# A change to a kernel

A Trainium2 kernel in Tile for eight cores. Each change is traced through the code before it is run; then its result is given, and at the end why.

## The inputs

From the reference program:

~~~python
kernel_name = 'mk_flamingo_gated_d1_seqx_r4_1186a5'
~~~

The reference program's inputs, by name, type and shape, before any split over the cores:

~~~text
x: bfloat16 [32, 256, 256]
ctx_2048: bfloat16 [32, 77, 512]
g_xattn: bfloat16 [1]
g_ffn: bfloat16 [1]
L0_xattn_Wq: bfloat16 [256, 1024]
L0_xattn_Wkv: bfloat16 [512, 2048]
L0_xattn_null_kv: bfloat16 [2, 64]
L0_xattn_Wout: bfloat16 [1024, 256]
L0_xattn_ln_scale: bfloat16 [256]
L0_xattn_ln_bias: bfloat16 [256]
L0_ffn_Wr: bfloat16 [256, 32]
L0_ffn_br: bfloat16 [32]
L0_ffn_Wg_s: bfloat16 [256, 128]
L0_ffn_bg_s: bfloat16 [128]
L0_ffn_Wu_s: bfloat16 [256, 128]
L0_ffn_bu_s: bfloat16 [128]
L0_ffn_Wd_s: bfloat16 [128, 256]
L0_ffn_bd_s: bfloat16 [256]
L0_ffn_Wg: bfloat16 [32, 256, 128]
L0_ffn_bg: bfloat16 [32, 128]
L0_ffn_Wu: bfloat16 [32, 256, 128]
L0_ffn_bu: bfloat16 [32, 128]
L0_ffn_Wd: bfloat16 [32, 128, 256]
L0_ffn_bd: bfloat16 [32, 256]
~~~

## The kernel

This version passes the check below.

~~~python
import concourse.bass as bass
import concourse.tile as tile
from concourse import mybir
from concourse.kernels.custom_comms.mesh import tile_mesh_allgather_device
BF = mybir.dt.bfloat16
F32 = mybir.dt.float32
ALU = mybir.AluOpType
ACTF = mybir.ActivationFunctionType
AX = mybir.AxisListType
def input_shard_spec():
    ax = ("core_a", "core_b", "hbm")
    return {"x": (ax, None, None), "ctx_2048": (ax, None, None)}
def kernel(tc, ins, outs):
    nc = tc.nc
    ins = {k: v[tuple(slice(None) for _ in v.shape)] for k, v in ins.items()}
    out = outs[0][:, :, :]
    NB, J = 4, 78
    with (
        tc.sbuf_pool(name="per", bufs=1) as per,
        tc.sbuf_pool(name="rot", bufs=2) as rot,
        tc.psum_pool(name="ps", bufs=1) as ps,
        tc.tile_pool(name="dr", bufs=1, space=bass.MemoryType.DRAM) as dr,
    ):
        pel = [None]
        def MM(*a, **k):
            r = nc.tensor.matmul(*a, **k)
            pel[0] = r.ins
            return r
        def TR(**k):
            r = nc.tensor.transpose(**k)
            pel[0] = r.ins
            return r
        class Rec:
            def __init__(self, eng):
                self.eng, self.ins = eng, None
            def __getattr__(self, name):
                f = getattr(self.eng, name)
                def run(*a, **k):
                    r = f(*a, **k)
                    self.ins = r.ins
                    return r
                return run
        dve = Rec(nc.vector)
        NBUF = {"w": 3, "a": 2, "x": 1, "y0": 1, "y1": 1}
        rings = {"w": [0, ["w"]], "a": [0, ["a", "y0", "a", "y1", "x"]]}
        marks = set()
        def P(ring, shape, dt, name):
            r = rings[ring]
            tag = r[1][r[0] % len(r[1])]
            r[0] += 1
            return ps.tile(shape, dt, tag=tag, bufs=NBUF[tag], name=name)
        def W(shape, dt=F32, name="w"):
            return P("w", shape, dt, name)
        def A(shape, dt=F32, name="a"):
            return P("a", shape, dt, name)
        cx = per.tile([77, 4, 512], BF, tag="cx", name="cx")
        cv = ins["ctx_2048"].rearrange("b m c -> m b c")
        nc.sync.dma_start(out=cx[:, :, 0:256], in_=cv[:, :, 0:256])
        nc.sync.dma_start(out=cx[:, :, 256:512], in_=cv[:, :, 256:512])
        nkt = per.tile([128, 1], BF, name="nkt")
        nkd = ins["L0_xattn_null_kv"].rearrange("t (d o) -> t d o", o=1)
        nc.scalar.dma_start(out=nkt[0:64, :], in_=nkd[0])
        nc.scalar.dma_start(out=nkt[64:128, :], in_=nkd[0])
        xs = per.tile([128, 8, 256], BF, name="xs")
        xv = ins["x"].rearrange("b (s p) d -> p (b s) d", p=128)
        wkv = per.tile([128, 4, 2048], BF, tag="wkv", name="wkv")
        wkv_d = ins["L0_xattn_Wkv"].rearrange("(k p) f -> p k f", p=128)
        nc.sync.dma_start(out=wkv[:, :, 0:256], in_=wkv_d[:, :, 0:256])
        nc.sync.dma_start(out=xs[:, 0:2], in_=xv[:, 0:2])
        nc.sync.dma_start(out=wkv[:, :, 256:512], in_=wkv_d[:, :, 256:512])
        nc.sync.dma_start(out=wkv[:, :, 512:1024], in_=wkv_d[:, :, 512:1024])
        nc.sync.dma_start(out=xs[:, 2:8], in_=xv[:, 2:8])
        wq = per.tile([128, 2, 1024], BF, name="wq")
        nc.sync.dma_start(out=wq[:], in_=ins["L0_xattn_Wq"].rearrange("(k p) f -> p k f", p=128))
        V = per.tile([J, NB, 16, 65], BF, name="V")
        nc.gpsimd.memset(V[:, :, :, 64:65], 1.0)
        nvd = ins["L0_xattn_null_kv"][1:2, :].unsqueeze(1).to_broadcast([1, 64, 64])
        nc.sync.dma_start(out=wkv[:, :, 1024:1536], in_=wkv_d[:, :, 1024:1536])
        nc.sync.dma_start(out=wkv[:, :, 1536:2048], in_=wkv_d[:, :, 1536:2048])
        nc.sync.dma_start(out=V[77:78, :, :, 0:64].rearrange("p b h d -> p (b h) d"), in_=nvd)
        wo = per.tile([128, 8, 256], BF, name="wo")
        nc.sync.dma_start(out=wo[:], in_=ins["L0_xattn_Wout"].rearrange("(k p) f -> p k f", p=128))
        gg = per.tile([128, 2], BF, name="gg")
        nc.sync.dma_start(out=gg[:, 0:1], in_=ins["g_xattn"].unsqueeze(0).to_broadcast([128, 1]))
        nc.sync.dma_start(out=gg[:, 1:2], in_=ins["g_ffn"].unsqueeze(0).to_broadcast([128, 1]))
        lsb = per.tile([128, 2, 256], BF, name="lsb")
        nc.sync.dma_start(out=lsb[:, 0, :], in_=ins["L0_xattn_ln_scale"].unsqueeze(0).to_broadcast([128, 256]))
        nc.sync.dma_start(out=lsb[:, 1, :], in_=ins["L0_xattn_ln_bias"].unsqueeze(0).to_broadcast([128, 256]))
        brb = per.tile([128, 32], BF, name="brb")
        nc.sync.dma_start(out=brb[:], in_=ins["L0_ffn_br"].unsqueeze(0).to_broadcast([128, 32]))
        wr = per.tile([128, 2, 32], BF, name="wr")
        nc.sync.dma_start(out=wr[:], in_=ins["L0_ffn_Wr"].rearrange("(p k) e -> p k e", k=2))
        bias_n = per.tile([66, 128], BF, name="bias_n")
        nc.sync.dma_start(out=bias_n[0:32, :], in_=ins["L0_ffn_bg"])
        nc.sync.dma_start(out=bias_n[32:33, :], in_=ins["L0_ffn_bg_s"].unsqueeze(0))
        nc.sync.dma_start(out=bias_n[33:65, :], in_=ins["L0_ffn_bu"])
        nc.sync.dma_start(out=bias_n[65:66, :], in_=ins["L0_ffn_bu_s"].unsqueeze(0))
        wg = per.tile([128, 33, 2, 128], BF, name="wg")
        wu = per.tile([128, 33, 2, 128], BF, name="wu")
        wd = per.tile([128, 33, 256], BF, name="wd")
        nc.sync.dma_start(out=wg[:, 32], in_=ins["L0_ffn_Wg_s"].rearrange("(p k) i -> p k i", k=2))
        nc.sync.dma_start(out=wu[:, 32], in_=ins["L0_ffn_Wu_s"].rearrange("(p k) i -> p k i", k=2))
        nc.sync.dma_start(out=wd[:, 32], in_=ins["L0_ffn_Wd_s"])
        bda = per.tile([33, 256], BF, name="bda")
        nc.sync.dma_start(out=bda[0:32, :], in_=ins["L0_ffn_bd"])
        nc.sync.dma_start(out=bda[32:33, :], in_=ins["L0_ffn_bd_s"].unsqueeze(0))
        for s in range(0, 32, 8):
            nc.sync.dma_start(out=wg[:, s:s + 8], in_=ins["L0_ffn_Wg"][s:s + 8].rearrange("e (p k) i -> p e k i", k=2))
            nc.sync.dma_start(out=wu[:, s:s + 8], in_=ins["L0_ffn_Wu"][s:s + 8].rearrange("e (p k) i -> p e k i", k=2))
            nc.sync.dma_start(out=wd[:, s:s + 8], in_=ins["L0_ffn_Wd"][s:s + 8].rearrange("e i h -> i e h"))
        zero = per.tile([128, 512], BF, name="zero")
        dve.memset(zero[:], 0.0)
        warm = W([128, 512], name="warm")
        for _ in range(8):
            MM(warm[:], lhsT=zero[:, 0:128], rhs=zero[:], start=True, stop=True)
        ident = per.tile([128, 128], BF, name="ident")
        dve.memset(ident[:], 0.0)
        nc.gpsimd.affine_select(out=ident[:], in_=ident[:], compare_op=ALU.not_equal, fill=1.0,
                                base=0, pattern=[[-1, 128]], channel_multiplier=1)
        mhalf = per.tile([128, 2], F32, name="mhalf")
        dve.memset(mhalf[:], -0.5)
        wT = per.tile([33, 1024], BF, name="wT")
        wdram = dr.tile([32, 1024], BF, name="wdram")
        xnT = per.tile([128, 2, 1024], BF, name="xnT")
        x1 = per.tile([128, 8, 256], F32, name="x1")
        cT = per.tile([128, 4, NB * 77], BF, name="cT")
        kT = per.tile([128, 8, NB, J], BF, name="kT")
        sel = per.tile([128, 8, J], BF, name="sel")
        mwide = per.tile([128, 8, 128], BF, name="mwide")
        bgu = per.tile([128, 66], F32, name="bgu")
        bgh = per.tile([128, 33], F32, name="bgh")
        tg = per.tile([128, 2], F32, name="tg")
        ls2 = per.tile([128, 256], F32, name="ls2")
        lb2 = per.tile([128, 256], F32, name="lb2")
        dve.memset(sel[:], 0.0)
        dve.memset(mwide[:], 0.0)
        dve.memset(wT[32:33, :], 1.0)
        def const1():
            for base in (0, -64):
                nc.gpsimd.affine_select(out=sel[:], in_=sel[:], compare_op=ALU.not_equal, fill=-1.0,
                                        base=base, pattern=[[-1, 8], [0, J]], channel_multiplier=1)
        def const2():
            nc.scalar.activation(out=tg[:], in_=gg[:], func=ACTF.Tanh)
            dve.tensor_scalar(out=ls2[:], in0=lsb[:, 0, :], scalar1=tg[:, 0:1], scalar2=None, op0=ALU.mult)
            dve.tensor_scalar(out=lb2[:], in0=lsb[:, 1, :], scalar1=tg[:, 0:1], scalar2=None, op0=ALU.mult)
        def biasT():
            pb = A([128, 66], BF, name="pb")
            TR(out=pb[:], in_=bias_n[:], identity=ident[0:66, 0:66])
            dve.tensor_copy(out=bgu[:], in_=pb[:])
            dve.tensor_scalar(out=bgh[:], in0=pb[:, 0:33], scalar1=0.5, scalar2=None, op0=ALU.mult)
        pows = [None]
        def ln_stats(src, n, eps, tag):
            st = rot.tile([128, n, 6], F32, tag=tag + "st", name="st")
            mv = rot.tile([128, n, 2], F32, tag=tag + "mv", name="mv", bufs=4)
            rs = rot.tile([128, n], F32, tag=tag + "rs", name="rs", bufs=4)
            for i, s in enumerate(src):
                dve.bn_stats(out=st[:, i, :], in_=s)
                dve.bn_aggr(out=mv[:, i, :], in_=st[:, i, :])
            nc.gpsimd.tensor_scalar(out=rs[:], in0=mv[:, :, 1], scalar1=float(eps), scalar2=None, op0=ALU.add)
            pows[0] = nc.gpsimd.tensor_tensor(out=rs[:], in0=rs[:], in1=mhalf[:, 0:n], op=ALU.pow)
            return mv, rs
        def ln1_stats(b):
            with tc.issue_after(dve.ins):
                ln1_stats_(b)
        def ln1_stats_(b):
            mv, rs = ln_stats([xs[:, 2 * b + i, :] for i in range(2)], 2, 1e-5, "l1")
            xn = rot.tile([128, 2, 256], BF, tag="xn", name="xn", bufs=4)
            for i in range(2):
                dve.tensor_scalar(out=xn[:, i, :], in0=xs[:, 2 * b + i, :], scalar1=mv[:, i, 0:1],
                                        scalar2=rs[:, i:i + 1], op0=ALU.subtract, op1=ALU.mult)
            xns[b] = xn
        xns = {}
        def ln1(b):
            xn = xns[b]
            pt = W([128, 2, 256], BF, name="pt")
            with tc.issue_after(pel[0]):
                for i in range(2):
                    for k in range(2):
                        TR(out=pt[:, k, i * 128:(i + 1) * 128], in_=xn[:, i, k * 128:(k + 1) * 128],
                           identity=ident[:])
            dve.tensor_copy(out=xnT[:, :, b * 256:(b + 1) * 256], in_=pt[:])
        def ctxT():
            dve.tensor_copy(out=kT[:, :, :, 77], in_=nkt[:].unsqueeze(2).to_broadcast([128, 8, NB]))
            for kk in range(2):
                pc = W([128, 2, NB, 78], BF, name="pc")
                for k in range(2):
                    for b in range(NB):
                        c0 = (2 * kk + k) * 128
                        TR(out=pc[:, k, b, 0:77], in_=cx[:, b, c0:c0 + 128], identity=ident[0:77, 0:77])
                nc.scalar.copy(out=cT[:, 2 * kk:2 * kk + 2].rearrange("p k (b j) -> p (k b) j", j=77),
                               in_=pc[:, :, :, 0:77].rearrange("p k b j -> p (k b) j"))
        def kproj(m):
            pk = W([128, NB, 77], name="pk")
            for k in range(4):
                mm = MM(pk[:].rearrange("p b j -> p (b j)"), lhsT=wkv[:, k, m * 128:(m + 1) * 128],
                                 rhs=cT[:, k], start=k == 0, stop=k == 3)
            nc.scalar.copy(out=kT[:, m, :, 0:77], in_=pk[:])
            return mm
        def vproj0(hh):
            pv = W([77, 512], name="pv")
            for k in range(4):
                MM(pv[:], lhsT=cT[:, k, 0:77], rhs=wkv[:, k, 1024 + hh * 512:1024 + (hh + 1) * 512],
                                 start=k == 0, stop=k == 3)
            nc.scalar.copy(out=V[0:77, 0, hh * 8:(hh + 1) * 8, 0:64], in_=pv[:].rearrange("p (h d) -> p h d", h=8))
        def vproj(c, hh):
            r0, nr = c * 128, (128, 103)[c]
            pv = W([128, 512], name="pv")
            for k in range(4):
                MM(pv[0:nr, :], lhsT=cT[:, k, 77 + r0:77 + r0 + nr],
                                 rhs=wkv[:, k, 1024 + hh * 512:1024 + (hh + 1) * 512], start=k == 0, stop=k == 3)
            vs = rot.tile([128, 512], BF, tag="vs", name="vs")
            nc.scalar.copy(out=vs[0:nr, :], in_=pv[0:nr, :])
            for b in range(1, 4):
                lo, hi = max(r0, (b - 1) * 77), min(r0 + nr, b * 77)
                if lo < hi:
                    nc.sync.dma_start(out=V[lo - (b - 1) * 77:hi - (b - 1) * 77, b, hh * 8:(hh + 1) * 8, 0:64],
                                      in_=vs[lo - r0:hi - r0, :].rearrange("p (h d) -> p h d", h=8))
        qTs = {}
        def qproj(b, j):
            if j == 0:
                qTs[b] = rot.tile([128, 8, 256], BF, tag="qT", name="qT", bufs=3)
            pq = A([128, 2, 256], name="pq")
            for i in range(2):
                m = 2 * j + i
                for k in range(2):
                    MM(pq[:, i, :], lhsT=wq[:, k, m * 128:(m + 1) * 128],
                                     rhs=xnT[:, k, b * 256:(b + 1) * 256], start=k == 0, stop=k == 1)
            nc.scalar.mul(out=qTs[b][:, 2 * j:2 * j + 2, :], in_=pq[:], mul=0.125)
        def attn(b):
            for j in range(4):
                qproj(b, j)
                yield
            qT = qTs[b]
            mT = rot.tile([128, 256], BF, tag="mT", name="mT")
            for tt in range(2):
                t = 2 * b + tt
                for q in range(2):
                    ss = [A([128, 4, J], name="s%d" % o) for o in range(2)]
                    for i in range(4):
                        p = 4 * q + i
                        for o in range(2):
                            MM(ss[o][:, i, :], lhsT=qT[64 * o:64 * o + 64, p, tt * 128:(tt + 1) * 128],
                                             rhs=kT[64 * o:64 * o + 64, p, b, :], start=True, stop=True)
                    for o in range(2):
                        dve.reduce_max(out=mwide[:, t, 64 * o + 4 * q:64 * o + 4 * q + 4], in_=ss[o][:], axis=AX.X)
                    yield
            pm = A([128, 256], BF, name="pm")
            with tc.issue_after(pel[0]):
                for tt in range(2):
                    TR(out=pm[:, tt * 128:(tt + 1) * 128], in_=mwide[:, 2 * b + tt, :], identity=ident[:])
            dve.tensor_copy(out=mT[:], in_=pm[:])
            yield
            eT = rot.tile([J, 8, 2, 256], BF, tag="eT", name="eT")
            for q in range(4):
                ss = [A([J, 512], name="sT%d" % o) for o in range(2)]
                for i in range(2):
                    p = 2 * q + i
                    for o in range(2):
                        MM(ss[o][:, i * 256:(i + 1) * 256], lhsT=kT[64 * o:64 * o + 64, p, b, :],
                                         rhs=qT[64 * o:64 * o + 64, p, :], start=True, stop=False)
                    for o in range(2):
                        MM(ss[o][:, i * 256:(i + 1) * 256], lhsT=sel[64 * o:64 * o + 64, p, :],
                                         rhs=mT[64 * o:64 * o + 64, :], start=False, stop=True)
                for o in range(2):
                    act_chain(nc.scalar.activation, out=eT[:, 2 * q:2 * q + 2, o, :],
                              in_=ss[o][:].rearrange("p (i t) -> p i t", i=2), func=ACTF.Exp)
            marks.add(b)
            yield
            obs = []
            with tc.issue_after(pows[0].ins):
                for t in (2 * b, 2 * b + 1):
                    nc.gpsimd.tensor_tensor(out=x1[:, t, :], in0=xs[:, t, :], in1=lb2[:], op=ALU.add)
            for tt in range(2):
                ob = rot.tile([128, 16, 64], BF, tag="ob", name="ob")
                obs.append(ob)
                for h0, g in ((0, 6), (6, 6), (12, 4)):
                    po = A([128, g, 65], name="po")
                    for i in range(g):
                        h = h0 + i
                        MM(po[:, i, :], lhsT=eT[:, h // 2, h % 2, tt * 128:(tt + 1) * 128],
                                         rhs=V[:, b, h, :], start=True, stop=True)
                    rr = rot.tile([128, g], F32, tag="rr%d" % g, name="rr")
                    dve.reciprocal(out=rr[:], in_=po[:, :, 64])
                    dve.tensor_tensor(out=ob[:, h0:h0 + g, :], in0=po[:, :, 0:64],
                                            in1=rr[:].unsqueeze(2).to_broadcast([128, g, 64]), op=ALU.mult)
                    yield
            oTs = []
            for tt in range(2):
                pt = A([128, 8, 128], BF, name="pt2")
                obf = obs[tt][:].rearrange("p h d -> p (h d)")
                for k in range(8):
                    TR(out=pt[:, k, :], in_=obf[:, k * 128:(k + 1) * 128], identity=ident[:])
                oT = rot.tile([128, 8, 128], BF, tag="oT", name="oT")
                nc.scalar.copy(out=oT[:], in_=pt[:])
                oTs.append(oT)
                yield
            x2 = rot.tile([128, 2, 256], BF, tag="x2", name="x2")
            for tt in range(2):
                t = 2 * b + tt
                px = A([128, 256], name="px")
                for k in range(8):
                    MM(px[:], lhsT=oTs[tt][:, k, :], rhs=wo[:, k, :], start=k == 0, stop=k == 7)
                mv, rs = ln_stats([px[:]], 1, 1e-6, "lo")
                tmp = rot.tile([128, 256], F32, tag="tmp", name="tmp")
                dve.scalar_tensor_tensor(out=tmp[:], in0=px[:], scalar=mv[:, 0, 0:1], in1=ls2[:],
                                               op0=ALU.subtract, op1=ALU.mult)
                dve.scalar_tensor_tensor(out=x1[:, t, :], in0=tmp[:], scalar=rs[:, 0:1], in1=x1[:, t, :],
                                               op0=ALU.mult, op1=ALU.add)
                yield
            mv, rs = ln_stats([x1[:, 2 * b + i, :] for i in range(2)], 2, 1e-5, "l2")
            for tt in range(2):
                t = 2 * b + tt
                dve.tensor_scalar(out=x2[:, tt, :], in0=x1[:, t, :], scalar1=mv[:, tt, 0:1], scalar2=rs[:, tt:tt + 1],
                                        op0=ALU.subtract, op1=ALU.mult)
            yield
            p2 = A([128, 2, 256], BF, name="p2")
            with tc.issue_after(pel[0]):
                for tt in range(2):
                    for k in range(2):
                        TR(out=p2[:, k, tt * 128:(tt + 1) * 128], in_=x2[:, tt, k::2], identity=ident[:])
            dve.tensor_copy(out=x2T[:, :, b * 256:(b + 1) * 256], in_=p2[:])
            yield
            pl = A([128, 2, 32], name="pl")
            with tc.issue_after(pel[0]):
                for tt in range(2):
                    t = 2 * b + tt
                    for k in range(2):
                        MM(pl[:, tt, :], lhsT=x2T[:, k, t * 128:(t + 1) * 128], rhs=wr[:, k, :],
                                         start=k == 0, stop=k == 1)
            lg = rot.tile([128, 2, 32], F32, tag="lg", name="lg")
            dve.tensor_tensor(out=lg[:], in0=pl[:], in1=brb[:].unsqueeze(1).to_broadcast([128, 2, 32]), op=ALU.add)
            af = rot.tile([128, 2, 32], F32, tag="af", name="af")
            nc.scalar.activation(out=lg[:], in_=lg[:], func=ACTF.Tanh, scale=0.5)
            dve.tensor_scalar(out=af[:], in0=lg[:], scalar1=0.5, scalar2=0.5, op0=ALU.mult, op1=ALU.add)
            m8 = rot.tile([128, 2, 8], F32, tag="m8", name="m8")
            rp = rot.tile([128, 2, 32], F32, tag="rp", name="rp")
            sm = rot.tile([128, 2], F32, tag="sm", name="sm")
            for tt in range(2):
                dve.max(out=m8[:, tt, :], in_=af[:, tt, :])
                dve.match_replace(out=rp[:, tt, :], in_to_replace=m8[:, tt, :], in_values=af[:, tt, :], imm_value=0.0)
            dve.reduce_sum(out=sm[:], in_=m8[:], axis=AX.X)
            dve.tensor_scalar(out=sm[:], in0=sm[:], scalar1=1e-9, scalar2=None, op0=ALU.add)
            dve.reciprocal(out=sm[:], in_=sm[:])
            dve.tensor_tensor(out=af[:], in0=af[:], in1=rp[:], op=ALU.subtract)
            wb = rot.tile([128, 2, 32], BF, tag="wb", name="wb")
            dve.tensor_tensor(out=wb[:], in0=af[:], in1=sm[:].unsqueeze(2).to_broadcast([128, 2, 32]), op=ALU.mult)
            yield
            pw = A([32, 256], BF, name="pw")
            with tc.issue_after(pel[0]):
                for tt in range(2):
                    TR(out=pw[:, tt * 128:(tt + 1) * 128], in_=wb[:, tt, :], identity=ident[:])
            dve.tensor_copy(out=wT[0:32, b * 256:(b + 1) * 256], in_=pw[:])
            nc.sync.dma_start(out=wdram[:, b * 256:(b + 1) * 256], in_=wT[0:32, b * 256:(b + 1) * 256])
            yield
        last_act = [None]
        tanh_form = [False]
        ffn_on = [False]
        NHEAD = 8
        def act_chain(f, **kw):
            if last_act[0] is None:
                r = f(**kw)
            else:
                with tc.issue_after(last_act[0]):
                    r = f(**kw)
            last_act[0] = r.ins
        def ffn_pair(bs):
            head = [32] + list(range(NHEAD))
            items = [(e, bs[:1]) for e in head] + [(e, bs) for e in range(NHEAD, 32)] + [(e, bs[1:]) for e in head]
            ys = {}
            pend = []
            def down(e, bl, h):
                for c, b in enumerate(bl):
                    first = b not in ys
                    if first:
                        ys[b] = ps.tile([128, 2, 256], F32, tag="y%d" % (b % 2), bufs=1, name="y")
                    for t in range(2):
                        MM(ys[b][:, t, :], lhsT=h[:, (2 * c + t) * 128:(2 * c + t + 1) * 128], rhs=wd[:, e, :],
                           start=first and t == 0, stop=False, skip_group_check=True)
            def finish(b):
                y = ys[b]
                of = rot.tile([128, 2, 256], BF, tag="of", name="of")
                for t in range(2):
                    MM(y[:, t, :], lhsT=wT[:, (2 * b + t) * 128:(2 * b + t + 1) * 128], rhs=bda[:],
                       start=False, stop=t == 1, skip_group_check=True)
                for t in range(2):
                    dve.scalar_tensor_tensor(out=of[:, t, :], in0=y[:, t, :], scalar=tg[:, 1:2],
                                             in1=x1[:, 2 * b + t, :], op0=ALU.mult, op1=ALU.add)
                ev = rot.tile([128, 8, 512], BF, tag="eT", name="ev")
                tile_mesh_allgather_device(tc, ev[:], of[:].rearrange("p t d -> p (t d)"),
                                           "R P F -> S P R F", replica_groups=[list(range(8))])
                ov = out.rearrange("(r c) (s p) d -> r p c s d", r=8, p=128)
                for r in range(8):
                    nc.sync.dma_start(out=ov[r, :, b], in_=ev[:, r].rearrange("p (t d) -> p t d", t=2))
            for n, (e, bl) in enumerate(items):
                T, t0 = 256 * len(bl), 256 * bl[0]
                if e < 32 and e % 4 == 0:
                    wbc = rot.tile([128, 4, 512], BF, tag="wbc", name="wbc", bufs=4)
                    nc.sync.dma_start(out=wbc[:, :, 0:T],
                                      in_=wdram[e:e + 4, t0:t0 + T].unsqueeze(0).to_broadcast([128, 4, T]))
                if len(bl) == 1:
                    gu = W([128, 2, 256], name="gu")
                    g, u = gu[:, 0, :], gu[:, 1, :]
                else:
                    g, u = W([128, 512], name="g")[:], W([128, 512], name="u")[:]
                for w_, p_ in ((wg, g), (wu, u)):
                    for k in range(2):
                        MM(p_, lhsT=w_[:, e, k, :], rhs=x2T[:, k, t0:t0 + T], start=k == 0, stop=k == 1)
                gb = rot.tile([128, 512], BF, tag="gb", name="gb", bufs=3)
                h1 = rot.tile([128, 512], BF, tag="h1", name="h1", bufs=4)
                tform = tanh_form[0]
                if tform:
                    th = rot.tile([128, 512], F32, tag="th", name="th", bufs=2)
                    act_chain(nc.scalar.activation, out=gb[:, 0:T], in_=g, func=ACTF.Identity, bias=bgh[:, e:e + 1], scale=0.5)
                    act_chain(nc.scalar.activation, out=th[:, 0:T], in_=g, func=ACTF.Tanh, bias=bgh[:, e:e + 1], scale=0.5)
                else:
                    act_chain(nc.scalar.activation, out=gb[:, 0:T], in_=g, func=ACTF.Silu, bias=bgu[:, e:e + 1])
                dve.scalar_tensor_tensor(out=h1[:, 0:T], in0=u, scalar=bgu[:, 33 + e:34 + e], in1=gb[:, 0:T],
                                         op0=ALU.add, op1=ALU.mult)
                h = h1
                if tform:
                    h = rot.tile([128, 512], BF, tag="h2", name="h2", bufs=2)
                    dve.scalar_tensor_tensor(out=h[:, 0:T], in0=th[:, 0:T], scalar=1.0, in1=h1[:, 0:T],
                                             op0=ALU.add, op1=ALU.mult)
                if e < 32:
                    hw = rot.tile([128, 512], BF, tag="h", name="h", bufs=5)
                    eng = nc.gpsimd if n % 2 == 0 or tform else dve
                    eng.tensor_tensor(out=hw[:, 0:T], in0=h[:, 0:T], in1=wbc[:, e % 4, 0:T], op=ALU.mult)
                    h = hw
                pend.append((e, bl, h))
                if len(pend) > 3:
                    down(*pend.pop(0))
                if n == len(items) - len(head) + 3:
                    finish(bs[0])
                yield
            for q in pend:
                down(*q)
            finish(bs[1])
            yield
        def ffn_last(b):
            t0 = b * 256
            hs = rot.tile([128, 512], BF, tag="hs", name="hs", bufs=1)
            hk = [per.tile([128, 16, 512], BF, tag="wkv", name="hk")]
            hk += [rot.tile([128, 8, 512], BF, tag="eT", name="hk") for _ in range(2)]
            ys = {}
            order = [32] + list(range(32))
            def hsel(e):
                if e == 32:
                    return hs[:]
                return hk[0][:, e, :] if e < 16 else hk[e // 8 - 1][:, e % 8, :]
            def down(e, t):
                MM(ys[t], lhsT=hsel(e)[:, t * 128:(t + 1) * 128], rhs=wd[:, e, :],
                   start=e == 32, stop=False)
            def bias(t):
                MM(ys[t], lhsT=wT[:, t0 + t * 128:t0 + (t + 1) * 128], rhs=bda[:], start=False, stop=True)
            def finish(t):
                of = rot.tile([128, 256], BF, tag="ofl", name="ofl")
                dve.scalar_tensor_tensor(out=of[:], in0=ys[t], scalar=tg[:, 1:2], in1=x1[:, 2 * b + t, :],
                                         op0=ALU.mult, op1=ALU.add)
                if t < 3:
                    ev = rot.tile([128, 8, 256], BF, tag="qT", name="evl", bufs=3)
                else:
                    ev = per.tile([128, 8, 256], BF, tag="cx", name="evl")
                tile_mesh_allgather_device(tc, ev[:], of[:], "R P F -> S P R F", replica_groups=[list(range(8))])
                ov = out.rearrange("(r c) (s p) d -> c s p r d", r=8, p=128)
                for r in range(0, 8, 2):
                    nc.sync.dma_start(out=ov[b + t // 2, t % 2, :, r:r + 2], in_=ev[:, r:r + 2])
            yl = ps.tile([128, 256], F32, tag="y0", bufs=1, name="yl")
            ys[0] = yl[:]
            pend = []
            for n, e in enumerate(order):
                if e < 32 and e % 4 == 0:
                    wbc = rot.tile([128, 4, 512], BF, tag="wbc", name="wbc", bufs=4)
                    nc.sync.dma_start(out=wbc[:], in_=wdram[e:e + 4, t0:t0 + 512].unsqueeze(0).to_broadcast([128, 4, 512]))
                g, u = W([128, 512], name="g"), W([128, 512], name="u")
                for p_, w_ in ((g, wg), (u, wu)):
                    for k in range(2):
                        MM(p_[:], lhsT=w_[:, e, k, :], rhs=x2T[:, k, t0:t0 + 512], start=k == 0, stop=k == 1)
                gb = rot.tile([128, 512], BF, tag="gb", name="gb", bufs=3)
                act_chain(nc.scalar.activation, out=gb[:], in_=g[:], func=ACTF.Silu, bias=bgu[:, e:e + 1])
                h1 = hs if e == 32 else rot.tile([128, 512], BF, tag="h1", name="h1", bufs=4)
                dve.scalar_tensor_tensor(out=h1[:], in0=u[:], scalar=bgu[:, 33 + e:34 + e], in1=gb[:],
                                         op0=ALU.add, op1=ALU.mult)
                if e < 32:
                    eng = nc.gpsimd if e % 2 == 1 and e < 30 else dve
                    eng.tensor_tensor(out=hsel(e), in0=h1[:], in1=wbc[:, e % 4, :], op=ALU.mult)
                pend.append(e)
                if len(pend) > 3:
                    e = pend.pop(0)
                    down(e, 0)
                yield
            for e in pend:
                down(e, 0)
            bias(0)
            finish(0)
            for t, tag in ((1, "y1"), (2, "x"), (3, "y0")):
                yl = ps.tile([128, 256], F32, tag=tag, bufs=1, name="yl")
                ys[t] = yl[:]
                for e in order:
                    down(e, t)
                bias(t)
                finish(t)
            yield
        def seq(*gens):
            for g in gens:
                yield from g
        def call(f, *a):
            f(*a)
            yield
        def merge(a, b, na, nb_):
            live = [a, b]
            while live:
                for g, n in ((a, na), (b, nb_)):
                    if g in live:
                        for _ in range(n):
                            if next(g, "end") == "end":
                                live.remove(g)
                                break
        def hp(g, off):
            while True:
                with tc.high_priority(off):
                    if next(g, "end") == "end":
                        return
                yield
        def zipped(a, b, na, nb_):
            while True:
                for _ in range(na):
                    if next(a, "end") == "end":
                        return
                take(b, nb_)
        def take(g, n):
            for _ in range(n):
                if next(g, "end") == "end":
                    return
        ctxT()
        kproj(0)
        kproj(1)
        ln1_stats(0)
        const1()
        for m in range(2, 8):
            kproj(m)
            if m == 5:
                ln1(0)
        for b in range(1, 4):
            ln1_stats(b)
        x2T = per.tile([128, 2, 1024], BF, tag="cx", name="x2T")
        a0, a1, a2, a3 = attn(0), attn(1), attn(2), attn(3)
        take(a0, 4)
        h0, h1 = hp(a0, 150), a1
        fill = [call(vproj0, 0), call(vproj0, 1), call(const2), call(ln1, 1), call(vproj, 0, 0), call(vproj, 0, 1)]
        for f in fill:
            take(h0, 1)
            take(f, 1)
        for _ in range(5):
            take(h0, 1)
            take(h1, 1)
        take(call(biasT), 1)
        for _ in range(4):
            take(h0, 1)
            take(h1, 1)
        take(call(vproj, 1, 0), 1)
        take(h0, 1)
        take(h1, 1)
        take(call(vproj, 1, 1), 1)
        while 1 not in marks:
            take(h1, 1)
        take(h0, 1)
        take(h1, 1)
        take(call(ln1, 2), 1)
        take(h0, 1)
        take(h1, 1)
        take(call(ln1, 3), 1)
        take(h0, 9)
        rings["a"] = [0, ["a", "y1", "a", "x"]]
        r1 = hp(h1, 150)
        f = ffn_pair([0, 1])
        n = 0
        while next(r1, "end") != "end":
            take(r1, 0)
            if n < NHEAD + 1:
                take(f, 1)
            else:
                take(a2, 1)
            n += 1
        rings["a"] = [0, ["a", "a", "x"]]
        ffn_on[0] = True
        merge(f, hp(seq(a2, a3), 150), 2, 3)
        rings["w"] = [0, ["w", "a", "w", "x", "a", "w"]]
        take(ffn_last(2), 99)
~~~

## The check

Each version is built for the chip and then run in the instruction-level simulator with its race detector on. The run must end, and the outputs must be finite and agree with the reference within bounds. A version can fail by a data race, a semaphore race, a deadlock, NaN or inf, wrong values, a read of memory that it has not written, or a refusal by the build. The simulator fills memory that was never written with NaN and refuses most reads of bytes that still belong to an earlier tile. Tile gives a tile its slot at its first write; tiles of one tag take their slots in the order in which the code first writes them, while other ready work may be reordered; a deadlock over slots is found when the kernel is built. The race detector takes semaphore waits and drains, with what follows from them, as order. Queue order serves between TensorE's matmuls and transposes, except in the row-tile case below; on another engine it does not order a compute instruction's write after an earlier compute instruction's read, whatever the distance. It also counts as data races, when nothing orders them, two engines on one PSUM bank and 32-partition quadrant, reads included; two matmuls from different row tiles of one tiling mode into one bank and quadrant; and two Pool instructions in which different Q7 cores both read or both write the same 16 partitions, the cores being counted from each operand's start partition. A wait on an engine's compute instruction covers its earlier compute instructions. Most reads of SBUF or PSUM bytes last written under another tensor's name are refused, padding included.

## Change 1, to the kernel above

~~~diff
--- before.py
+++ after.py
@@ -363,6 +363,12 @@
                 with tc.issue_after(last_act[0]):
                     r = f(**kw)
             last_act[0] = r.ins
+        wpre = {}
+        rest = []
+        def load_wbc_last(g4):
+            wbc = rot.tile([128, 4, 512], BF, tag="wbc", name="wbc", bufs=4)
+            nc.sync.dma_start(out=wbc[:], in_=wdram[4 * g4:4 * g4 + 4, 512:1024].unsqueeze(0).to_broadcast([128, 4, 512]))
+            wpre[g4] = wbc
         def ffn_pair(bs):
             head = [32] + list(range(NHEAD))
             items = [(e, bs[:1]) for e in head] + [(e, bs) for e in range(NHEAD, 32)] + [(e, bs[1:]) for e in head]
@@ -434,6 +440,10 @@
                 yield
             for q in pend:
                 down(*q)
+            while next(rest[0], "end") != "end":
+                pass
+            for g4 in range(2):
+                load_wbc_last(g4)
             finish(bs[1])
             yield
         def ffn_last(b):
@@ -469,8 +479,9 @@
             pend = []
             for n, e in enumerate(order):
                 if e < 32 and e % 4 == 0:
-                    wbc = rot.tile([128, 4, 512], BF, tag="wbc", name="wbc", bufs=4)
-                    nc.sync.dma_start(out=wbc[:], in_=wdram[e:e + 4, t0:t0 + 512].unsqueeze(0).to_broadcast([128, 4, 512]))
+                    if e // 4 not in wpre:
+                        load_wbc_last(e // 4)
+                    wbc = wpre[e // 4]
                 g, u = W([128, 512], name="g"), W([128, 512], name="u")
                 for p_, w_ in ((g, wg), (u, wu)):
                     for k in range(2):
@@ -583,6 +594,7 @@
             n += 1
         rings["a"] = [0, ["a", "a", "x"]]
         ffn_on[0] = True
-        merge(f, hp(seq(a2, a3), 150), 2, 3)
+        rest.append(hp(seq(a2, a3), 150))
+        merge(f, rest[0], 2, 3)
         rings["w"] = [0, ["w", "a", "w", "x", "a", "w"]]
         take(ffn_last(2), 99)
~~~

### Trace

1. The diff, hunk by hunk.
 - Hunk 1: adds the dict `wpre`, the list `rest`, and `load_wbc_last(g4)`. The function takes a tile of pool `rot`, tag `wbc`, `bufs=4`, shape [128, 4, 512] BF, and fills it by `nc.sync.dma_start` from `wdram` rows 4*g4 to 4*g4+3, columns 512:1024.
 - Hunk 2: at the tail of `ffn_pair`, after the last `down` calls and before `finish(bs[1])`, it drains the generator `rest[0]` and loads groups 0 and 1.
 - Hunk 3: in `ffn_last`, the inline allocation and load become a lookup in `wpre`, with a load where the group is absent.
 - Hunk 4: `hp(seq(a2, a3), 150)` is put into `rest`, and the same object goes to `merge`.
 - No PSUM bank, explicit semaphore or new tag is touched.

2. Names and Python order. Is `rest[0]` there when it is read? `f = ffn_pair([0, 1])` is advanced before `rest.append`, inside the `r1` loop.
 - `head` has 9 entries, so `items` has 9 + 24 + 9 = 42, each ending in a `yield`; the drain stands after all 42.
 - The `r1` loop gives `f` steps only under `if n < NHEAD + 1`, which is 9 steps. The read of `rest[0]` therefore comes 33 items later, after the append.

3. Could the drain re-enter a running generator? `merge` calls `next(g, "end")` on one generator at a time, and `hp` is suspended at its own `yield`, outside its `with tc.high_priority(off)`, while `f` runs. No re-entry exists.

4. Is anything left in `rest[0]` when the drain starts? Yields of `attn`: 4 (qproj), 4 (max), 1 (mT), 1 (exp), 6 (po), 2 (oT), 2 (px), 1 (x2), 1 (x2T), 1 (router), 1 (wdram), which is 24.
 - `a1` gets 5 + 4 + 1 = 10 steps before the last `vproj`; step 10 runs `marks.add(b)`.
 - It then gets 1 more, the `while` takes none, and two more `take(h1, 1)` make 13. `r1` has 11 yields left.
 - Trips n = 0..8 feed `f`; n = 9 and 10 feed `a2` twice.
 - `a2` has 22 yields left and `a3` 24: 46 in `rest[0]`.

5. The merge rounds, with 2 steps of `f` and 3 of `b`.
 - After 15 rounds `f` has made 30 steps and `b` 45.
 - Round 16: `f` makes steps 31 and 32, then `b` makes its 46th yield and returns on the next call, so `live.remove(b)` runs.
 - Round 17: `f` makes step 33, its 42nd item, and then step 34, which enters the tail. `next(rest[0], "end")` returns "end" at once.
 - The drain is thus a guard that does nothing here, and the emission order of `a2` and `a3` is unchanged. Had it run, `merge` would later have found an exhausted generator and removed it by the same "end" test.

6. The data under the early load. `load_wbc_last(0)` reads `wdram` columns 512:1024. Who writes them?
 - `nc.sync.dma_start(out=wdram[:, b * 256:(b + 1) * 256], ...)` with b = 2 gives 512:768, and with b = 3 gives 768:1024, over all 32 rows.
 - Both stand just before the last yield of their `attn`, so both were emitted by round 16. The load is emitted in round 17.
 - `wdram` is a tile of pool `dr`, so this is a tracked read after write, and Tile puts a wait on the write's completion. That wait matters: by the Trainium skill's page on DMA, two DMAs on one queue are not ordered, and only the full completion semaphore shows landed data. The dependency comes from the tile, not from the queue.

7. Same bytes as before? The old source was `wdram[e:e + 4, t0:t0 + 512]` with t0 = 2*256 = 512. The new one with g4 = e // 4 gives rows e..e+3 and columns 512:1024. First trip e = 0: rows 0:4. Middle e = 16: rows 16:20. Last e = 28: rows 28:32. The shapes, dtype and issuing engine are identical, and the broadcast is on the source side, which the DMA page allows.

8. The `wbc` slots. `ffn_pair` writes tiles 0 and 1 (head, e = 0, 4), 2 to 7 (e = 8..28) and 8 and 9 (tail, e = 0, 4). The tail's `load_wbc_last` calls then write 10 and 11, and `ffn_last` writes 12 to 17.
 - Four slots: tile 10 needs tile 6 freed (e = 24..27 of the pair), and tile 11 needs tile 7 (e = 28..31).
 - Their only readers are the `eng.tensor_tensor(... in1=wbc[:, e % 4, 0:T] ...)` lines, all emitted before the tail.
 - Tiles 8 and 9 stay live until the multiplies of the tail items, also emitted earlier.
 - The order of first writes in the tag is still 0..17.

9. Could the earlier place make a slot cycle? The readers of tiles 6 and 7 depend on `x2T` of b = 0 and 1, on `W` tiles and on earlier `wbc` loads. None depends on `finish(1)` or on `ffn_last`.
 - The wait of the new loads on SP ahead of the output DMAs of `finish(bs[1])` is for `wdram` of b = 3. That comes from the `attn(3)` chain, which needs neither `ev` nor the gather of b = 1.
 - Tile 12 (g4 = 2) waits for tile 8, whose readers precede `finish(bs[1])` too.
 - No edge runs back, so there is no cycle.

10. Does `wpre` hold slots by keeping Python references? A release depends on the accesses of the tile. `qTs` likewise keeps four tiles of tag `qT`, three slots, and three `evl` tiles still follow them. Tile 10 is read for e = 0..3; its slot is next taken by tile 14 at e = 16. Tile 11 is read for e = 4..7 and replaced at e = 20. No read follows a replacement.

11. The lookup in `ffn_last`. Order is 32, 0, 1, ..., 31. At n = 0, e = 32 skips the block. At e = 0 and 4 the key exists; at e = 8, 12, ..., 28 it is absent, so one load is made per group. `wbc` stays bound for the three following e. The rebinding `e = pend.pop(0)` comes after every use of e in that trip and before `for` sets it again.

12. Neighbours and space. No compute instruction is added or moved, so Pool, VectorE, ScalarE and TensorE keep their order in the code. Tag `wbc` keeps 4 slots of 4096 bytes, so SBUF does not grow. `finish(bs[1])` keeps its `ev` of tag `eT` before the `hk` tiles of that tag. The body of `tile_mesh_allgather_device` is left out; its arguments and the order of its calls are unchanged. The loads are emitted outside `high_priority`.

13. Weighing. The riskiest new access is the load of tile 10 from `wdram` columns 768:1024 before `finish(1)`. It closes on the count of step 5: the write of b = 3 is emitted a round earlier, and the drain loop would force it in any case. No fault was found in slots, values or generator use, so a pass is forecast.

Verdict before the run: it passes the check (chance of passing: 93 in 100).

### Result

The version passed the check.

## Why change 1 passed

A near version produced NaN or inf:

~~~text
concourse.bass_interp.WorkerFailure: Worker process crashed during simulation: 1 (exit code 1), 2 (exit code 1), 3 (exit code 1), 4 (exit code 1), 5 (exit code 1), 6 (exit code 1), 7 (exit code 1), 8 (exit code 1)
Worker 1 raised bass_rust.NonfiniteError: wdram_182 has 131072 nan elements, 50%
(The other workers' errors are in this exception's `raised`, and on stderr.)
~~~

From that version to this one:

~~~diff
--- before.py
+++ after.py
@@ -365,4 +365,5 @@
             last_act[0] = r.ins
         wpre = {}
+        rest = []
         def load_wbc_last(g4):
             wbc = rot.tile([128, 4, 512], BF, tag="wbc", name="wbc", bufs=4)
@@ -437,10 +438,11 @@
                 if n == len(items) - len(head) + 3:
                     finish(bs[0])
-                if n == len(items) - 5:
-                    for g4 in range(2):
-                        load_wbc_last(g4)
                 yield
             for q in pend:
                 down(*q)
+            while next(rest[0], "end") != "end":
+                pass
+            for g4 in range(2):
+                load_wbc_last(g4)
             finish(bs[1])
             yield
@@ -593,5 +595,6 @@
         rings["a"] = [0, ["a", "a", "x"]]
         ffn_on[0] = True
-        merge(f, hp(seq(a2, a3), 150), 2, 3)
+        rest.append(hp(seq(a2, a3), 150))
+        merge(f, rest[0], 2, 3)
         rings["w"] = [0, ["w", "a", "w", "x", "a", "w"]]
         take(ffn_last(2), 99)
~~~

The weak point is the early load of `wdram` columns 512:1024. Tile tracks accesses in the order in which the code makes them: a load sees a write through Tile's dependency only if the write was emitted first.

The DMA of `attn(3)` writes columns 768:1024 just before its last yield. `a1` has made 12 steps when `r1` starts, so the `r1` loop runs 12 trips: 9 for `f`, 3 for `a2`. `rest[0]` then holds 21 + 24 = 45 steps, and its last is made in merge round 15. The new loads come after `for q in pend:`, in `f`'s 34th merge step, round 17. `while next(rest[0], "end") != "end":` meets an exhausted generator, so here the place alone suffices; the drain keeps the order if counts change.

The near version loaded at `n == len(items) - 5`, n = 37. That is `f`'s 29th merge step, at the start of round 15, when the generator `hp(seq(a2, a3), 150)`, which that version passed straight to `merge`, had made 42 steps. The last three steps of `a3` were missing, its `wdram` write among them. Half of each loaded row was unwritten: 128 × 4 × 512 = 262144 elements, half being 131072, which is the message's "131072 nan elements, 50%" exactly.

On a chip. No chip run of this version is shown, and a pass in the simulator leaves that open.

The trace in hindsight. Steps 5 and 6 decided it, by emission order; their conclusion survives a miscount.

Step 4, "two more `take(h1, 1)` make 13": the total is 12. So "11 yields left" is 12, "n = 9 and 10 feed `a2` twice" is n = 9, 10 and 11, three times, "22 yields left" is 21, and "46 in `rest[0]`" is 45.

Step 5, "`b` makes its 46th yield": the 45th and last falls in round 15, and round 16 only finds the end. Step 13, "emitted a round earlier": two rounds, 15 against 17.

Step 9's claim of no cycle over slots is settled for this build by the pass. Step 12 holds from the diff and the count of steps: the gather's body is not printed, but its arguments and the order of its calls are unchanged.

To carry over. When a load is moved earlier between interleaved generators, count the steps to the last writer of every column it reads, and place the load after that write in emission order.
